# A change to a kernel

A Trainium2 kernel in Tile for eight cores. Each change is traced through the code before it is run; then its result is given, and at the end why.

## The inputs

From the reference program:

~~~python
kernel_name = 'mk_seq_postln_d1_jaxref_r4_957358'
~~~

The reference program's inputs, by name, type and shape, before any split over the cores:

~~~text
L0_attn_x: bfloat16 [16, 512, 256]
L0_attn_wq: bfloat16 [256, 256]
L0_attn_bq: bfloat16 [256]
L0_attn_wk: bfloat16 [256, 256]
L0_attn_bk: bfloat16 [256]
L0_attn_wv: bfloat16 [256, 256]
L0_attn_bv: bfloat16 [256]
L0_attn_wp: bfloat16 [256, 256]
L0_attn_bp: bfloat16 [256]
L0_ffn_gate_w: bfloat16 [32, 256]
L0_ffn_gate_up_w: bfloat16 [32, 256, 256]
L0_ffn_down_w: bfloat16 [32, 256, 128]
~~~

## The kernel

This version passes the check below.

~~~python
import numpy as np
import ml_dtypes
import concourse.bass as bass
from concourse import mybir
from concourse.kernels.custom_comms.mesh import tile_mesh_allgather_device
F32 = mybir.dt.float32
BF = mybir.dt.bfloat16
ACTF = mybir.ActivationFunctionType
ALU = mybir.AluOpType
AX = mybir.AxisListType
EPS = 1e-5
KAPPA = 0.02 * 16.0
C0 = 13.0
CAP = 64
NC = CAP // 16
Y_BUFS = 2
WARM = True
FR = 63.0 / 128.0
MAGIC = 12582912.0
F16 = mybir.dt.float16
U16 = mybir.dt.uint16
def input_shard_spec():
    return {"L0_attn_x": (("core_a", "core_b", "hbm"), None, None)}
def _tables():
    half = np.arange(8, dtype=np.float64)
    alpha = 1.0 / 10000.0 ** (2.0 * half / 16)
    ang = np.arange(512, dtype=np.float64)[None, :] * alpha[:, None]
    c, s = np.cos(ang), np.sin(ang)
    blk = np.concatenate([c, c, -s, s], 0)
    trig = np.tile(blk, (4, 1)).astype(np.float32)
    expand = np.zeros((128, 256), np.float32)
    for o in range(128):
        h, d = divmod(o, 16)
        base = (h // 4) * 128 + 32 * (h % 4)
        expand[o, base + d] = 1
        expand[o, base + 16 + (d + 8) % 16] = 1
    dq = np.zeros((128, 128), np.float32)
    dk = np.zeros((128, 128), np.float32)
    aq = np.zeros((128, 128), np.float32)
    for i in range(4):
        for d in range(16):
            for r in (d, 16 + d):
                dq[32 * i + r, 32 * i + d] = 0.25
                dk[32 * i + r, 32 * i + d] = 1
        aq[32 * i:32 * i + 32, 32 * i + 16] = -KAPPA / 16.0
    ident = np.eye(128, dtype=np.float32)
    tri = (np.arange(128)[:, None] <= np.arange(128)[None, :]).astype(np.float32)
    tristrict = (np.arange(128)[:, None] < np.arange(128)[None, :]).astype(np.float32)
    ones = np.ones((128, 128), np.float32)
    cb = np.concatenate([ident, tri, expand, dq, dk, aq, tristrict, ones], 1).astype(ml_dtypes.bfloat16)
    krow = np.zeros((128, 1), np.float32)
    krow[16::32] = 1
    p = np.arange(128)
    eoff = np.tile(np.tile(np.arange(32) * CAP + 1, 2)[None, :], (128, 1))
    mask16 = (p[:, None] // 16 == np.arange(8)[None, :])
    rsel = (p[:, None] % 16 == p[None, :] % 16)
    cf = np.concatenate([trig, krow, np.full((128, 4), -0.5), eoff, mask16, rsel], 1).astype(np.float32)
    ia = np.broadcast_to(np.arange(16)[None, :, None], (128, 16, 64)).reshape(128, -1)
    ib = np.broadcast_to(np.arange(NC)[None, :, None] - 64, (128, NC, 64)).reshape(128, -1)
    tk = np.broadcast_to(p[:, None, None] + 128 * np.arange(2)[None, :, None], (128, 2, 32)).reshape(128, -1)
    ch = np.concatenate([ia, ib, tk, rsel], 1).astype(np.float16)
    return cb, cf, ch
def kernel(tc, ins, outs):
    nc = tc.nc
    x, out = ins["L0_attn_x"], outs[0]
    cb_np, cf_np, ch_np = _tables()
    cb_d = nc.inline_tensor(cb_np, name="cb")
    cf_d = nc.inline_tensor(cf_np, name="cf")
    ch_d = nc.inline_tensor(ch_np, name="ch")
    from contextlib import ExitStack
    with ExitStack() as st:
        cp = st.enter_context(tc.tile_pool(name="cp", bufs=1))
        wk_ = st.enter_context(tc.tile_pool(name="wk", bufs=2))
        pp = st.enter_context(tc.tile_pool(name="pp", bufs=3))
        ps_s = st.enter_context(tc.tile_pool(name="ps_s", bufs=2, space=bass.MemoryType.PSUM))
        ps_m = st.enter_context(tc.tile_pool(name="ps_m", bufs=3, space=bass.MemoryType.PSUM))
        ps_y = st.enter_context(tc.tile_pool(name="ps_y", bufs=1, space=bass.MemoryType.PSUM))
        ps_a = st.enter_context(tc.tile_pool(name="ps_a", bufs=2, space=bass.MemoryType.PSUM))
        warm = cp.tile([128, 512], BF, name="warm")
        nc.vector.memset(warm[:], 0.0)
        wact = cp.tile([128, 8], BF, name="wact")
        nc.scalar.activation(wact[:], warm[:, 0:8], ACTF.Exp)
        for i in range(14):
            ps = ps_m.tile([128, 512], F32, name="mm")
            nc.tensor.matmul(ps[:], warm[:, 0:128], warm[:], start=True, stop=True)
        xT = []
        for b in range(2):
            xT.append(cp.tile([128, 2, 512], BF, name="xT%d" % b))
            if b == 0:
                nc.sync.dma_start_transpose(xT[b][:], x[b])
        cb = cp.tile([128, cb_np.shape[1]], BF, name="cbt")
        nc.scalar.dma_start(cb[:], cb_d[:, :])
        wn = {}
        for n in ("wq", "wk"):
            wn[n] = cp.tile([128, 2, 256], BF, name=n + "n")
            nc.scalar.dma_start(wn[n][:], ins["L0_attn_" + n][:, :].rearrange("(m p) c -> p m c", p=128))
        bcol = cp.tile([128, 3, 2], BF, name="bcol")
        for i, n in enumerate(("bq", "bk", "bv")):
            nc.gpsimd.dma_start(bcol[:, i, :], ins["L0_attn_" + n][:].rearrange("(m p) -> p m", p=128))
        cf = cp.tile([128, cf_np.shape[1]], F32, name="cft")
        nc.scalar.dma_start(cf[:], cf_d[:, :])
        wT = {}
        for n in ("wv", "wp"):
            wT[n] = cp.tile([128, 2, 256], BF, name=n + "T")
            nc.sync.dma_start_transpose(wT[n][:], ins["L0_attn_" + n][:, :])
        nc.sync.dma_start_transpose(xT[1][:], x[1])
        gT = cp.tile([128, 2, 32], BF, name="gT")
        nc.sync.dma_start_transpose(gT[:], ins["L0_ffn_gate_w"][:, :])
        res = cp.tile([128, 8, 256], BF, name="res")
        X = res
        for b in range(2):
            nc.scalar.dma_start(X[:, 4 * b:4 * b + 4, :], x[b].rearrange("(t p) c -> p t c", p=128))
        bpr = cp.tile([128, 256], BF, name="bpr")
        nc.gpsimd.dma_start(bpr[:], ins["L0_attn_bp"][:].unsqueeze(0).to_broadcast([128, 256]))
        ch = cp.tile([128, ch_np.shape[1]], F16, name="cht")
        nc.scalar.dma_start(ch[:], ch_d[:, :])
        guT = cp.tile([128, 2, 8192], BF, name="guT")
        dT = cp.tile([128, 1, 8192], BF, name="dT")
        for i in range(4):
            nc.sync.dma_start_transpose(guT[:, :, i * 2048:(i + 1) * 2048], ins["L0_ffn_gate_up_w"][8 * i:8 * i + 8].rearrange("e r c -> (e r) c"))
            nc.sync.dma_start_transpose(dT[:, :, i * 2048:(i + 1) * 2048], ins["L0_ffn_down_w"][8 * i:8 * i + 8].rearrange("e r c -> (e r) c"))
        o = [0]
        def cut(t, n):
            o[0] += n
            return t[:, o[0] - n:o[0]]
        ident, tri, expand, dq, dk, aq, tris, ones = [cut(cb, n) for n in (128, 128, 256, 128, 128, 128, 128, 128)]
        o[0] = 0
        trig, krow, mhalf, eoff, mask16, rsel = [cut(cf, n) for n in (512, 1, 4, 64, 8, 128)]
        o[0] = 0
        ia, ib, tk, rep16 = [cut(ch, n) for n in (1024, NC * 64, 64, 128)]
        wext = {}
        for n in ("wq", "wk"):
            wext[n] = cp.tile([128, 2, 512], BF, name=n + "x")
            for kc in range(2):
                ps = ps_m.tile([128, 512], F32, name="mm")
                for m in range(2):
                    nc.tensor.matmul(ps[:, m * 256:(m + 1) * 256], wn[n][:, m, kc * 128:(kc + 1) * 128], expand, start=True, stop=True)
                if kc == 0:
                    nc.vector.tensor_copy(wext[n][:, kc, :], ps[:])
                else:
                    nc.scalar.copy(wext[n][:, kc, :], ps[:])
        bext = cp.tile([128, 2, 4], F32, name="bext")
        for i in range(2):
            ps = ps_m.tile([128, 4], F32, name="mm")
            for g in range(4):
                nc.tensor.matmul(ps[:, g:g + 1], expand[:, (g % 2) * 128:(g % 2) * 128 + 128], bcol[:, i, g // 2:g // 2 + 1], start=True, stop=True)
            nc.vector.tensor_copy(bext[:, i, :], ps[:])
        def make_xr():
            bps = ps_m.tile([128, 256], F32, name="mm")
            for kc in range(2):
                nc.tensor.matmul(bps[:], bcol[:, 2, kc:kc + 1].to_broadcast([128, 128]), wT["wp"][:, kc, :], start=kc == 0, stop=kc == 1)
            brow = wk_.tile([128, 256], F32, name="brow", bufs=1)
            nc.vector.tensor_tensor(brow[:], bps[:], bpr[:], ALU.add)
            nc.vector.tensor_copy(BR[0:1, :], brow[0:1, :])
            bhi = wk_.tile([128, 256], BF, name="bhi", bufs=1)
            nc.vector.tensor_copy(bhi[:], brow[:])
            nc.vector.tensor_tensor(BR[32:33, :], brow[32:33, :], bhi[32:33, :], ALU.subtract)
        RL = cp.tile([128, 8, 16], F32, name="RL")
        OV = cp.tile([128, 4], F32, name="OV")
        res2 = cp.tile([128, 528], BF, name="res2")
        BR = cp.tile([128, 256], BF, name="BR")
        nc.gpsimd.memset(BR[:], 0.0)
        z = cp.tile([128, 8, 256], BF, name="z")
        zT = [xT[b][:].rearrange("p k s -> p (k s)").rearrange("p (s k) -> p s k", k=2) for b in range(2)]
        idx1 = [cp.tile([128, 8, 34], U16, name="idx1%d" % b) for b in range(4)]
        idx2 = [cp.tile([128, 2, 66], U16, name="idx2%d" % b) for b in range(4)]
        for b in range(4):
            nc.gpsimd.memset(idx1[b][:], 0)
            nc.gpsimd.memset(idx2[b][:], 0)
        def ln_stats(src):
            mv = wk_.tile([128, 2], F32, name="mv")
            bs = wk_.tile([128, 6], F32, name="bs")
            nc.vector.bn_stats(bs[:], src)
            nc.vector.bn_aggr(mv[:], bs[:])
            ve = wk_.tile([128, 1], F32, name="ve")
            nc.vector.tensor_scalar(ve[:], mv[:, 1:2], EPS, None, ALU.add)
            rs = wk_.tile([128, 1], F32, name="rs")
            nc.gpsimd.tensor_tensor(rs[:], ve[:], mhalf[:, 0:1], ALU.pow)
            return mv, rs
        def ln_apply(dst, src, mv, rs):
            nb = wk_.tile([128, 1], F32, name="nb")
            nc.vector.scalar_tensor_tensor(nb[:], mv[:, 0:1], -1.0, rs[:], ALU.mult, ALU.mult)
            nc.scalar.activation(dst, src, ACTF.Identity, scale=rs[:], bias=nb[:])
        rots, vas, prepped = {}, {}, set()
        def prep(b, safe=False):
            rot = {}
            va = wk_.tile([128, 4, 16, 17], BF, name="va")
            nc.gpsimd.memset(va[:, :, :, 16:17], 1.0)
            rots[b], vas[b] = rot, va
            for i, n in enumerate(("wq", "wk")):
                rot[n] = wk_.tile([128, 4, 512], BF, name="rot" + n)
            items = [(g, i) for g in range(4) for i in range(2)]
            qts = {}
            def proj(n_):
                g, i = items[n_]
                n = ("wq", "wk")[i]
                ps = ps_m.tile([128, 512], F32, name="mm")
                for kc in range(2):
                    nc.tensor.matmul(ps[:], wext[n][:, kc, g * 128:(g + 1) * 128], xT[b][:, kc, :], start=kc == 0, stop=kc == 1)
                qts[n_] = ps
            def mix(n_):
                g, i = items[n_]
                ps = qts[n_]
                qt = wk_.tile([128, 512], BF, name="qt", bufs=3)
                nc.vector.scalar_tensor_tensor(qt[:], ps[:], bext[:, i, g:g + 1], trig, ALU.add, ALU.mult)
                sq = None
                if i == 0 and not safe:
                    sq = wk_.tile([128, 512], BF, name="sq")
                    (nc.vector if b == 0 else nc.gpsimd).tensor_tensor(sq[:], qt[:], qt[:], ALU.mult)
                qts[n_] = (qt, sq)
            def rotate(n_):
                g, i = items[n_]
                qt, sq = qts[n_]
                ps2 = ps_m.tile([128, 512], F32, name="mm")
                if i == 0:
                    nc.tensor.matmul(ps2[:], dq, qt[:], start=True, stop=safe)
                    if not safe:
                        nc.tensor.matmul(ps2[:], aq, sq[:], start=False, stop=True)
                else:
                    nc.tensor.matmul(ps2[:], dk, qt[:], start=True, stop=True)
                qts[n_] = ps2
            def evac(n_):
                g, i = items[n_]
                ps2 = qts.pop(n_)
                if i == 0:
                    nc.scalar.copy(rot["wq"][:, g, :], ps2[:])
                else:
                    nc.scalar.activation(rot["wk"][:, g, :], ps2[:], ACTF.Identity, bias=krow)
            def vproj(t):
                ps = ps_a.tile([128, 256], F32, name="acc")
                for kc in range(2):
                    nc.tensor.matmul(ps[:], xT[b][:, kc, t * 128:(t + 1) * 128], wT["wv"][:, kc, :], start=kc == 0, stop=kc == 1)
                vps[t] = ps
            def vevac(t):
                nc.scalar.copy(va[:, t, :, 0:16], vps.pop(t)[:].rearrange("p (h d) -> p h d", d=16))
            vps = {}
            for n_ in range(11):
                if 0 <= n_ - 3:
                    evac(n_ - 3)
                if 0 <= n_ - 1 < 8:
                    mix(n_ - 1)
                if n_ < 8:
                    proj(n_)
                if 0 <= n_ - 2 < 8:
                    rotate(n_ - 2)
                if n_ % 2 == 1 and n_ < 8:
                    vproj(n_ // 2)
                elif n_ % 2 == 0 and 0 < n_ <= 8:
                    vevac(n_ // 2 - 1)
                yield
            prepped.add(b)
        ready = set()
        started, attended = set(), set()
        def attention(b, safe=False):
            rot, va = rots[b], vas[b]
            units = []
            for q in range(4):
                per = {0: 8, 1: 4, 2: 2, 3: 2}[q]
                for g0 in range(0, 4, per // 2):
                    for r0 in (0, 2):
                        hs = [4 * (g0 + g) + r0 + r for r in range(2) for g in range(per // 2)]
                        units.append((q, hs, g0 == 0 and r0 == 0, g0 + per // 2 == 4 and r0 == 2))
            yps_of = {}
            pend = []
            def scores(u):
                q, hs, _, _ = u
                per = len(hs)
                nk = q + 1
                stride = 1024 // per
                half = per // 2
                sps = [ps_s.tile([128, 512], F32, name="s") for d in range(2)]
                for d in range(2):
                    for k in range(half):
                        h = hs[d * half + k]
                        r = 32 * (h % 4)
                        for kb in range(nk):
                            o = k * stride + kb * 128
                            nc.tensor.matmul(sps[d][:, o:o + 128], rot["wk"][r:r + 32, h // 4, kb * 128:(kb + 1) * 128], rot["wq"][r:r + 32, h // 4, q * 128:(q + 1) * 128], start=True, stop=True)
                P = pp.tile([128, per, nk * 128], BF, name="P")
                for d in range(2):
                    nc.scalar.activation(P[:, d * half:(d + 1) * half, :], sps[d][:].rearrange("p (j c) -> p j c", j=half)[:, :, 0:nk * 128], ACTF.Exp, bias=-C0)
                return P
            def mask(u, P):
                q, per = u[0], len(u[1])
                nc.vector.tensor_tensor(P[:, :, q * 128:(q + 1) * 128], P[:, :, q * 128:(q + 1) * 128], tri.unsqueeze(1).to_broadcast([128, per, 128]), ALU.mult)
            def pv(u, P):
                q, hs, first, last = u
                nk = q + 1
                if first:
                    yps_of[q] = ps_y.tile([128, 16, 17], F32, name="yps")
                yps = yps_of[q]
                for j, h in enumerate(hs):
                    for kb in range(nk):
                        nc.tensor.matmul(yps[:, h, :], P[:, j, kb * 128:(kb + 1) * 128], va[:, kb, h, :], start=first and j == 0 and kb == 0, stop=kb == nk - 1, skip_group_check=True)
                if last:
                    tails.append([lambda: finish(q, yps), lambda: tail0(q), lambda: tail0b(q), lambda: tail1(q), lambda: tail1b(q), lambda: tail2(q), lambda: tail3(q), lambda: tail3b(q)])
            def finish(q, yps):
                rl = RL[:, 4 * b + q, :].unsqueeze(2)
                nc.vector.reciprocal(rl, yps[:, :, 16:17])
                ysb = wk_.tile([128, 16, 16], BF, name="ysb")
                nc.vector.tensor_tensor(ysb[:], yps[:, :, 0:16], rl.to_broadcast([128, 16, 16]), ALU.mult)
                hold[q] = ysb
            tails = []
            hold = {}
            def tail0(q):
                ysb = hold[q]
                yTp = ps_a.tile([128, 2, 128], BF, name="acc")
                for kc in range(2):
                    nc.tensor.transpose(yTp[:, kc, :], ysb[:, kc * 8:(kc + 1) * 8, :].rearrange("p h d -> p (h d)"), ident)
                hold[q] = yTp
            def tail0b(q):
                yTp = hold[q]
                yT = wk_.tile([128, 2, 128], BF, name="yT")
                nc.scalar.copy(yT[:], yTp[:])
                hold[q] = yT
            def tail1(q):
                yT = hold[q]
                pr = ps_a.tile([128, 256], F32, name="acc")
                nc.tensor.matmul(pr[:], ident, X[:, 4 * b + q, :], start=True, stop=False)
                nc.tensor.matmul(pr[:], ones, BR[:], start=False, stop=False)
                for kc in range(2):
                    nc.tensor.matmul(pr[:], yT[:, kc, :], wT["wp"][:, kc, :], start=False, stop=kc == 1)
                hold[q] = pr
            def tail1b(q):
                pr = hold[q]
                hold[q] = (pr,) + ln_stats(pr[:])
            def tail2(q):
                pr, mv, rs = hold[q]
                ln_apply(z[:, 4 * b + q, :], pr[:], mv, rs)
            def tail3(q):
                ps = ps_a.tile([128, 2, 128], BF, name="acc")
                for kc in range(2):
                    nc.tensor.transpose(ps[:, kc, :], z[:, 4 * b + q, kc * 128:(kc + 1) * 128], ident)
                hold[q] = ps
            def tail3b(q):
                ps = hold[q]
                nc.scalar.copy(zT[b][:, q * 128:(q + 1) * 128, :].rearrange("p t k -> p k t"), ps[:])
                ready.add(4 * b + q)
            def run_tail():
                run_tail_once()
                if not eactive:
                    run_tail_once()
            def run_tail_once():
                for tl in tails[:2]:
                    tl.pop(0)()
                if tails and not tails[0]:
                    tails.pop(0)
            if safe:
                for q in range(4):
                    yps = ps_y.tile([128, 16, 17], F32, name="yps")
                    nk = q + 1
                    for h in range(16):
                        r, g = 32 * (h % 4), h // 4
                        sp = ps_s.tile([128, 512], F32, name="s")
                        nc.tensor.matmul(sp[:, 0:nk * 128], rot["wq"][r:r + 32, g, q * 128:(q + 1) * 128], rot["wk"][r:r + 32, g, 0:nk * 128], start=True, stop=True)
                        nc.vector.scalar_tensor_tensor(sp[:, q * 128:nk * 128], tris, -1e30, sp[:, q * 128:nk * 128], ALU.mult, ALU.add)
                        nm = wk_.tile([128, 1], F32, name="nm")
                        nc.vector.reduce_max(nm[:], sp[:, 0:nk * 128], AX.X)
                        nc.vector.tensor_scalar(nm[:], nm[:], -1.0, None, ALU.mult)
                        P = pp.tile([128, 512], BF, name="P")
                        nc.scalar.activation(P[:, 0:nk * 128], sp[:, 0:nk * 128], ACTF.Exp, bias=nm[:])
                        pt = ps_m.tile([128, 512], BF, name="mm")
                        for kb in range(nk):
                            nc.tensor.transpose(pt[:, kb * 128:(kb + 1) * 128], P[:, kb * 128:(kb + 1) * 128], ident)
                        PT = pp.tile([128, 512], BF, name="P")
                        nc.vector.tensor_copy(PT[:, 0:nk * 128], pt[:, 0:nk * 128])
                        for kb in range(nk):
                            nc.tensor.matmul(yps[:, h, :], PT[:, kb * 128:(kb + 1) * 128], va[:, kb, h, :], start=h == 0 and kb == 0, stop=kb == nk - 1, skip_group_check=True)
                    finish(q, yps)
                    for f in (tail0, tail0b, tail1, tail1b, tail2, tail3, tail3b):
                        f(q)
                return
            pend = []
            for u in units + [None, None]:
                if pend:
                    mask(*pend[-1]) if u is not None or len(pend) == 2 else None
                if u is not None:
                    started.add(4 * b + u[0] - 1)
                    P = scores(u)
                if len(pend) == 2 or u is None:
                    pv(*pend.pop(0))
                if u is not None:
                    pend.append((u, P))
                run_tail()
                yield
            attended.add(b)
            while tails:
                run_tail()
                yield
        state = {}
        def route(u):
            b, par = u // 2, u % 2
            st_ = state[u] = {}
            zu = zT[b][:, par * 256:(par + 1) * 256, :]
            lg = ps_a.tile([128, 2, 32], F32, name="acc")
            for t in range(2):
                for kc in range(2):
                    nc.tensor.matmul(lg[:, t, :], zu[:, t * 128:(t + 1) * 128, kc], gT[:, kc, :], start=kc == 0, stop=kc == 1)
            yield
            lgs = wk_.tile([128, 2, 32], F32, name="lgs")
            nc.scalar.copy(lgs[:], lg[:])
            yield
            t8 = wk_.tile([128, 2, 8], F32, name="t8")
            sel = wk_.tile([128, 2, 32], F32, name="sel")
            M = wk_.tile([128, 2, 32], BF, name="M")
            for t in range(2):
                nc.vector.max(t8[:, t, :], lgs[:, t, :])
            for t in range(2):
                nc.vector.match_replace(sel[:, t, :], t8[:, t, :], lgs[:, t, :], -3e38)
            nc.vector.tensor_tensor(M[:], sel[:], lgs[:], ALU.not_equal)
            ls = wk_.tile([128, 2, 32], F32, name="ls")
            nc.vector.tensor_tensor(ls[:], lgs[:], t8[:, :, 0:1].to_broadcast([128, 2, 32]), ALU.subtract)
            yield
            posp = ps_a.tile([128, 64], F32, name="acc")
            nc.tensor.matmul(posp[:], tris, M[:].rearrange("p t e -> p (t e)"), start=True, stop=True)
            ex = wk_.tile([128, 2, 32], F32, name="ex")
            nc.scalar.activation(ex[:], ls[:], ACTF.Exp)
            yield
            pos = wk_.tile([128, 64], F32, name="pos")
            nc.scalar.copy(pos[:], posp[:])
            wm = wk_.tile([128, 2, 32], F32, name="wm")
            nc.vector.tensor_tensor(wm[:], ex[:], M[:], ALU.mult)
            sm = wk_.tile([128, 2], F32, name="sm")
            nc.vector.reduce_sum(sm[:], wm[:], AX.X)
            nc.vector.reciprocal(sm[:], sm[:])
            nc.vector.tensor_tensor(wm[:], wm[:], sm[:].unsqueeze(2).to_broadcast([128, 2, 32]), ALU.mult)
            yield
            c = wk_.tile([128, 64], F32, name="c")
            Mf = M[:].rearrange("p t e -> p (t e)")
            nc.vector.tensor_scalar(c[:], pos[:], 1.0 / 16, -7.5 / 16, ALU.mult, ALU.add)
            nc.vector.tensor_scalar(c[:], c[:], MAGIC, MAGIC, ALU.add, ALU.subtract)
            rm = wk_.tile([128, 64], F16, name="rm")
            nc.vector.scalar_tensor_tensor(rm[:], c[:], -16.0, pos[:], ALU.mult, ALU.add)
            cm = wk_.tile([128, 64], F16, name="cm")
            nc.vector.scalar_tensor_tensor(cm[:], Mf, -64.0, c[:], ALU.mult, ALU.add)
            junk = wk_.tile([128, 64], F32, name="junk")
            nc.vector.scalar_tensor_tensor(junk[:], pos[:], CAP - 0.5, Mf, ALU.is_gt, ALU.mult, accum_out=OV[:, u:u + 1])
            A = wk_.tile([128, 16, 64], F16, name="A")
            nc.vector.tensor_tensor(A[:], ia.rearrange("p (r e) -> p r e", r=16), rm[:].unsqueeze(1).to_broadcast([128, 16, 64]), ALU.is_equal)
            B = wk_.tile([128, NC, 64], F16, name="B")
            nc.vector.tensor_tensor(B[:], ib.rearrange("p (r e) -> p r e", r=NC), cm[:].unsqueeze(1).to_broadcast([128, NC, 64]), ALU.is_equal)
            nc.vector.tensor_tensor(B[:], B[:], tk.unsqueeze(1).to_broadcast([128, NC, 64]), ALU.mult)
            yield
            ip = ps_a.tile([16, 32, 2, NC], F32, name="acc")
            for e in range(32):
                for t in range(2):
                    nc.tensor.matmul(ip[:, e, t, :], A[:, :, t * 32 + e], B[:, :, t * 32 + e], start=e == 0 and t == 0, stop=True, skip_group_check=True)
                if e in (10, 21):
                    yield
            key = wk_.tile([128, 2, 32], F32, name="key")
            keyf = key[:].rearrange("p t e -> p (t e)")
            nc.vector.tensor_tensor(keyf, pos[:], eoff, ALU.add)
            nc.vector.scalar_tensor_tensor(key[:], wm[:], FR, key[:], ALU.mult, ALU.add)
            nc.vector.tensor_tensor(key[:], key[:], M[:], ALU.mult)
            yield
            i16 = wk_.tile([16, 64 * NC], F16, name="i16")
            nc.scalar.copy(i16[:], ip[:].rearrange("p e t c -> p (e t c)"))
            k8 = wk_.tile([128, 2, 8], F32, name="k8")
            for t in range(2):
                nc.vector.max(k8[:, t, :], key[:, t, :])
            s8 = wk_.tile([128, 2, 8], F32, name="s8")
            nc.vector.tensor_scalar(s8[:], k8[:], MAGIC, MAGIC + 1, ALU.add, ALU.subtract)
            w8 = wk_.tile([128, 2, 8], F32, name="w8")
            nc.vector.scalar_tensor_tensor(w8[:], k8[:], -1.0, s8[:], ALU.add, ALU.subtract)
            wb = wk_.tile([128, 2, 8], BF, name="wb", bufs=4)
            nc.vector.tensor_scalar(wb[:], w8[:], 0.5 / FR, None, ALU.mult)
            D = wk_.tile([128, 16, 8], F32, name="D")
            nc.vector.tensor_tensor(D[:], s8[:].rearrange("p t j -> p (t j)").unsqueeze(2).to_broadcast([128, 16, 8]), mask16.unsqueeze(1).to_broadcast([128, 16, 8]), ALU.mult)
            yield
            ipr = ps_a.tile([128, 64 * NC], F32, name="acc")
            nc.tensor.matmul(ipr[:], rep16[0:16, :], i16[:], start=True, stop=True)
            ip2 = ps_a.tile([128, 128], F32, name="acc")
            nc.tensor.matmul(ip2[:], rsel, D[:].rearrange("p a c -> p (a c)"), start=True, stop=True)
            yield
            nc.vector.tensor_copy(idx1[u][:, :, 0:32], ipr[:].rearrange("p (i c) -> p i c", c=32))
            nc.vector.tensor_copy(idx2[u][:, :, 0:64], ip2[:].rearrange("p (t c) -> p t c", t=2))
            st_["w8"] = wb
            routed.add(u)
            yield
        def new_y():
            return wk_.tile([128, 128 * CAP + 128], BF, name="y", bufs=Y_BUFS)
        routed, done, combined, eactive = set(), set(), set(), set()
        def stream_e():
            xgs, ys = {}, {}
            def gather(u, i):
                if (u, i) in xgs:
                    return
                b, par = u // 2, u % 2
                zu = zT[b][:, par * 256:(par + 1) * 256, :]
                xg = xgs[u, i] = wk_.tile([128, 516, 2], BF, name="xg", bufs=8)
                nc.gpsimd.indirect_copy(xg[:].rearrange("p s k -> p (s k)").bitcast(F32), zu.rearrange("p s k -> p (s k)").bitcast(F32), idx1[u][:, i, 0:33], i_know_this_is_slow=True)
            def gu(u, t, i):
                xi = xgs[u, i]
                gp = ps_m.tile([128, 2, 4, 64], F32, name="mm")
                if WARM:
                    nc.tensor.matmul(gp[:].rearrange("p m v s -> p (m v s)"), ident, guT[:, 0, 0:512], start=True, stop=True)
                for m in range(2):
                    for v in range(4):
                        e = 4 * i + v
                        s0 = v * 128 + t * 64
                        for kc in range(2):
                            nc.tensor.matmul(gp[:, m, v, :], guT[:, kc, e * 256 + m * 128:e * 256 + (m + 1) * 128], xi[:, s0:s0 + 64, kc], start=kc == 0, stop=kc == 1)
                th = wk_.tile([128, 4, 64], BF, name="th")
                nc.scalar.activation(th[:], gp[:, 0, :, :], ACTF.Tanh, scale=0.5)
                return gp, th
            def glu(gp, th):
                a1 = wk_.tile([128, 4, 64], BF, name="a1")
                nc.vector.scalar_tensor_tensor(a1[:], th[:], 1.0, gp[:, 0, :, :], ALU.add, ALU.mult)
                h = wk_.tile([128, 4, 64], BF, name="h", bufs=3)
                nc.vector.tensor_tensor(h[:], a1[:], gp[:, 1, :, :], ALU.mult)
                return h
            def down(u, t, i, h):
                op = ps_m.tile([128, 2, 4 * CAP], F32, name="mm")
                for m in range(2):
                    for v in range(4):
                        e = 4 * i + v
                        nc.tensor.matmul(op[:, m, v * CAP:(v + 1) * CAP], dT[:, 0, e * 256 + m * 128:e * 256 + (m + 1) * 128], h[:, v, :], start=True, stop=True)
                return op
            def store(u, t, i, op):
                dst = ys[u][:, t, 4 * i * CAP:(4 * i + 4) * CAP, :].rearrange("p s m -> p m s")
                nc.scalar.copy(dst, op[:])
            items = [(u, t, i) for u in range(4) for t in range(2) for i in range(8)]
            n = 0
            q1 = q2 = q3 = None
            while n < len(items) or q1 or q2 or q3:
                nq2 = (q1[0], glu(*q1[1])) if q1 else None
                if q3:
                    store(*q3[0], q3[1])
                    if q3[0][2] == 7:
                        done.add(q3[0][:2])
                q1 = None
                if n < len(items) and items[n][0] in routed and (items[n][0] < 2 or (items[n][0] - 2, 1) in combined):
                    u, t, i = items[n]
                    if t == 0 and i == 0:
                        yt = new_y()[:, 0:128 * CAP].rearrange("p (t s k) -> p t s k", t=2, k=2)
                        ys[u] = state[u]["y"] = yt
                    if t == 0:
                        for k in range(i, min(i + 4, 8)):
                            gather(u, k)
                    q1 = ((u, t, i), gu(u, t, i))
                    if t == 1 and u + 1 in routed and i >= 1:
                        gather(u + 1, i - 1)
                    n += 1
                    eactive.add(1)
                q3 = (q2[0], down(*q2[0], q2[1])) if q2 else None
                q2 = nq2
                yield
        def combine(u, t):
            y, w8 = state[u]["y"], state[u]["w8"]
            pace = 0 if (u, t) == (3, 1) else 3
            yg = wk_.tile([128, 2, 516, 2], BF, name="yg")
            for i in range(2):
                nc.gpsimd.indirect_copy(yg[:, i].rearrange("p s k -> p (s k)").bitcast(F32), y[:, t].rearrange("p s k -> p (s k)").bitcast(F32), idx2[u][:, t, 32 * i:32 * i + 33], i_know_this_is_slow=True)
                yield
            combined.add((u, t))
            for _ in range(pace):
                yield
            yw = wk_.tile([128, 1024, 2], BF, name="yw", bufs=1)
            po = None
            for i in range(2):
                wp_ = ps_a.tile([128, 512], F32, name="acc")
                for j in range(4):
                    nc.tensor.matmul(wp_[:, j * 128:(j + 1) * 128], w8[:, t, 4 * i + j:4 * i + j + 1].to_broadcast([128, 128]), ident, start=True, stop=True)
                yield
                nc.vector.tensor_tensor(yw[:, 512 * i:512 * i + 512, :], yg[:, i, 0:512, :], wp_[:].unsqueeze(2).to_broadcast([128, 512, 2]), ALU.mult)
            yield
            po = ps_a.tile([128, 2, 128], F32, name="acc")
            pof = po[:].rearrange("p k c -> p (k c)")
            nc.tensor.matmul(pof, ident, z[:, 2 * u + t, :], start=True, stop=False, skip_group_check=True)
            for kc in range(2):
                for j in range(8):
                    nc.tensor.matmul(po[:, kc, :], yw[:, j * 128:(j + 1) * 128, kc], ident, start=False, stop=j == 7, skip_group_check=True)
            yield
            mv, rs = ln_stats(pof)
            yield
            ln_apply(res2[:, t * 256:(t + 1) * 256] if u == 2 else res[:, 2 * u + t, :], pof, mv, rs)
            yield
        every = [nc.dram_tensor("every%d" % b, [8, 128, 1024], BF) for b in range(2)]
        mine = [nc.dram_tensor("mine%d" % b, [128, 1024], BF) for b in range(2)]
        groups = [list(range(8))]
        def send(b):
            nc.sync.dma_start(mine[b][:, :], res[:, 4 * b:4 * b + 4, :].rearrange("p t c -> p (t c)"))
            tile_mesh_allgather_device(tc, every[b][:, :, :], mine[b][:, :], replica_groups=groups)
            for r in range(8):
                eng = nc.sync if r % 2 == 0 else nc.scalar
                eng.dma_start(out[2 * r + b].rearrange("(t p) c -> p t c", p=128), every[b][r].rearrange("p (t c) -> p t c", c=256))
        land = {}
        def send_unit(u):
            if u == 2:
                land["t"] = new_y()
            n = 528 if u == 2 else 512
            o_ = 0 if u == 2 else 8 * 528
            dst = land["t"][:, o_:o_ + 8 * n].rearrange("p (r f) -> p r f", r=8)
            src = res2[:] if u == 2 else res[:, 6:8, :].rearrange("p t c -> p (t c)")
            tile_mesh_allgather_device(tc, dst, src, "R P F -> S P R F", replica_groups=groups)
            ov = out.rearrange("(r b) (s t p) c -> b s p r t c", b=2, s=2, p=128)[1, u % 2]
            for t in range(2):
                for i in range(2):
                    eng = nc.sync if i == 0 else nc.scalar
                    eng.dma_start(ov[:, 4 * i:4 * i + 4, t, :], dst[:, 4 * i:4 * i + 4, t * 256:(t + 1) * 256])
            return dst
        def local_flag():
            ok = wk_.tile([128, 128], F32, name="ok", bufs=1)
            rlf = RL[:].rearrange("p t h -> p (t h)")
            cnt = wk_.tile([128, 3], F32, name="cnt", bufs=1)
            nc.vector.tensor_scalar(ok[:], rlf, 1e30, None, ALU.is_lt)
            nc.vector.scalar_tensor_tensor(ok[:], rlf, 1e-30, ok[:], ALU.is_gt, ALU.mult, accum_out=cnt[:, 0:1])
            nc.vector.reduce_sum(cnt[:, 1:2], OV[:], AX.X)
            nc.vector.tensor_tensor(cnt[:, 2:3], cnt[:, 1:2], cnt[:, 0:1], ALU.subtract)
            nc.vector.tensor_scalar(res2[:, 512:528], cnt[:, 2:3].to_broadcast([128, 16]), -127.5, None, ALU.is_gt)
        def global_flag(dst):
            fs = wk_.tile([128, 8, 1], F32, name="fs", bufs=1)
            nc.vector.tensor_copy(fs[:], dst[:, :, 512:513])
            f1 = wk_.tile([128, 1], BF, name="f1", bufs=1)
            nc.vector.reduce_max(f1[:], fs[:].rearrange("p r o -> p (r o)"), AX.X)
            fp = ps_a.tile([128, 1], F32, name="acc")
            nc.tensor.matmul(fp[:], ones, f1[:], start=True, stop=True)
            fi = wk_.tile([128, 1], mybir.dt.int32, name="fi", bufs=1)
            nc.vector.tensor_scalar(fi[:], fp[:], 0.5, None, ALU.is_gt)
            return fi
        def safe_moe(b):
            cps = ps_m.tile([32, 512], BF, name="mm")
            for t in range(4):
                lg = ps_a.tile([128, 32], F32, name="acc")
                for kc in range(2):
                    nc.tensor.matmul(lg[:], zT[b][:, t * 128:(t + 1) * 128, kc], gT[:, kc, :], start=kc == 0, stop=kc == 1)
                lgs = wk_.tile([128, 2, 32], F32, name="lgs")
                l0, sel = lgs[:, 0, :], lgs[:, 1, :]
                nc.vector.tensor_copy(l0, lg[:])
                t8 = wk_.tile([128, 2, 8], F32, name="t8")
                nc.vector.max(t8[:, 0, :], l0)
                nc.vector.match_replace(sel, t8[:, 0, :], l0, -3e38)
                nc.vector.tensor_tensor(sel, sel, l0, ALU.not_equal)
                ex = wk_.tile([128, 2, 32], F32, name="ex")
                nc.vector.tensor_scalar(ex[:, 0, :], l0, t8[:, 0, 0:1], None, ALU.subtract)
                nc.scalar.activation(ex[:, 0, :], ex[:, 0, :], ACTF.Exp)
                nc.vector.tensor_tensor(ex[:, 0, :], ex[:, 0, :], sel, ALU.mult)
                sm = wk_.tile([128, 2], F32, name="sm")
                nc.vector.reduce_sum(sm[:, 0:1], ex[:, 0, :], AX.X)
                nc.vector.reciprocal(sm[:, 0:1], sm[:, 0:1])
                M = wk_.tile([128, 2, 32], BF, name="M")
                nc.vector.tensor_scalar(M[:, 0, :], ex[:, 0, :], sm[:, 0:1], 0.5, ALU.mult, ALU.mult)
                nc.tensor.transpose(cps[:, t * 128:(t + 1) * 128], M[:, 0, :], ident)
            cT = wk_.tile([128, 512], BF, name="qt", bufs=3)
            nc.vector.memset(cT[:], 0.0)
            nc.vector.tensor_copy(cT[0:32, :], cps[:])
            yt = new_y()
            accf = yt[:, 0:2048].bitcast(F32)
            accb = yt[:, 2048:3072]
            nc.vector.memset(accf, 0.0)
            for e in range(32):
                gu_ = []
                for m in range(2):
                    p_ = ps_m.tile([128, 512], F32, name="mm")
                    for kc in range(2):
                        nc.tensor.matmul(p_[:], guT[:, kc, e * 256 + m * 128:e * 256 + (m + 1) * 128], zT[b][:, :, kc], start=kc == 0, stop=kc == 1)
                    gu_.append(p_)
                wp_ = ps_a.tile([128, 512], F32, name="acc")
                nc.tensor.matmul(wp_[:], ident[:, e:e + 1].to_broadcast([128, 128]), cT[:], start=True, stop=True)
                h = pp.tile([128, 512], BF, name="P")
                nc.scalar.activation(h[:], gu_[0][:], ACTF.Tanh, scale=0.5)
                nc.vector.scalar_tensor_tensor(h[:], h[:], 1.0, gu_[0][:], ALU.add, ALU.mult)
                nc.vector.tensor_tensor(h[:], h[:], gu_[1][:], ALU.mult)
                nc.vector.tensor_tensor(h[:], h[:], wp_[:], ALU.mult)
                for m in range(2):
                    op = ps_s.tile([128, 512], F32, name="s")
                    nc.tensor.matmul(op[:], dT[:, 0, e * 256 + m * 128:e * 256 + (m + 1) * 128], h[:], start=True, stop=True)
                    nc.vector.tensor_tensor(accf[:, m * 512:(m + 1) * 512], accf[:, m * 512:(m + 1) * 512], op[:], ALU.add)
            nc.vector.tensor_copy(accb, accf)
            for t in range(4):
                ps = ps_a.tile([128, 256], F32, name="acc")
                nc.tensor.matmul(ps[:], ident, z[:, 4 * b + t, :], start=True, stop=False, skip_group_check=True)
                for kc in range(2):
                    nc.tensor.matmul(ps[:, kc * 128:(kc + 1) * 128], accb[:, kc * 512 + t * 128:kc * 512 + (t + 1) * 128], ident, start=False, stop=True, skip_group_check=True)
                mv, rs = ln_stats(ps[:])
                ln_apply(res[:, 4 * b + t, :], ps[:], mv, rs)
        def recompute():
            for b in range(2):
                nc.sync.dma_start(res[:, 4 * b:4 * b + 4, :], x[b].rearrange("(t p) c -> p t c", p=128))
                ps = ps_m.tile([128, 2, 512], BF, name="mm")
                for t in range(4):
                    for kc in range(2):
                        nc.tensor.transpose(ps[:, kc, t * 128:(t + 1) * 128], res[:, 4 * b + t, kc * 128:(kc + 1) * 128], ident)
                nc.vector.tensor_copy(xT[b][:], ps[:])
                drain(prep(b, safe=True))
                drain(attention(b, safe=True))
                safe_moe(b)
            for b in range(2):
                send(b)
        def drain(*gens, fast=None):
            gens = list(gens)
            while gens:
                for g_ in list(gens):
                    try:
                        next(g_)
                        if g_ is fast and not eactive:
                            next(g_)
                    except StopIteration:
                        gens.remove(g_)
        def stream_a():
            yield from attention(0)
            while 1 not in prepped:
                yield
            yield from attention(1)
        def stream_p():
            while 1 not in started:
                yield
            yield from prep(1)
        def stream_r():
            for u in range(4):
                while not {2 * u, 2 * u + 1} <= ready:
                    yield
                if u == 1:
                    nc.sync.dma_start(every[0][0][:, 0:2], cb[:, 0:2])
                yield from route(u)
        flagged, finished = [], set()
        def stream_c(t):
            for u in range(4):
                while (u, t) not in done or (t == 1 and (u, 0) not in combined):
                    yield
                yield from combine(u, t)
                finished.add((u, t))
                if {(u, 0), (u, 1)} <= finished:
                    if u == 1:
                        send(0)
                    elif u == 2:
                        local_flag()
                        flagged.append(send_unit(2))
                    elif u == 3:
                        send_unit(3)
        drain(prep(0))
        make_xr()
        r_ = stream_r()
        drain(stream_a(), stream_e(), stream_p(), r_, stream_c(0), stream_c(1), fast=r_)
        fi = global_flag(flagged[0])
        bad = nc.values_load(fi[0:1, 0:1], min_val=0, max_val=1)
        with tc.If(bad > 0):
            recompute()
~~~

## The check

Each version is built for the chip and then run in the instruction-level simulator with its race detector on. The run must end, and the outputs must be finite and agree with the reference within bounds. A version can fail by a data race, a semaphore race, a deadlock, NaN or inf, wrong values, a read of memory that it has not written, or a refusal by the build. The simulator fills memory that was never written with NaN and refuses most reads of bytes that still belong to an earlier tile. Tile gives a tile its slot at its first write; tiles of one tag take their slots in the order in which the code first writes them, while other ready work may be reordered; a deadlock over slots is found when the kernel is built.

## Change 1, to the kernel above

~~~diff
--- before.py
+++ after.py
@@ -14,7 +14,7 @@
 CAP = 64
 NC = CAP // 16
 Y_BUFS = 2
-WARM = True
+WARM = False
 FR = 63.0 / 128.0
 MAGIC = 12582912.0
 F16 = mybir.dt.float16
@@ -489,92 +489,112 @@
                 zu = zT[b][:, par * 256:(par + 1) * 256, :]
                 xg = xgs[u, i] = wk_.tile([128, 516, 2], BF, name="xg", bufs=8)
                 nc.gpsimd.indirect_copy(xg[:].rearrange("p s k -> p (s k)").bitcast(F32), zu.rearrange("p s k -> p (s k)").bitcast(F32), idx1[u][:, i, 0:33], i_know_this_is_slow=True)
-            def gu(u, t, i):
-                xi = xgs[u, i]
-                gp = ps_m.tile([128, 2, 4, 64], F32, name="mm")
+            def gu(u, k):
+                xi = xgs[u, k // 2]
+                gp = ps_m.tile([128, 2, 2, 128], F32, name="mm")
                 if WARM:
                     nc.tensor.matmul(gp[:].rearrange("p m v s -> p (m v s)"), ident, guT[:, 0, 0:512], start=True, stop=True)
                 for m in range(2):
-                    for v in range(4):
-                        e = 4 * i + v
-                        s0 = v * 128 + t * 64
+                    for v in range(2):
+                        e = 2 * k + v
+                        s0 = (e % 4) * 128
                         for kc in range(2):
-                            nc.tensor.matmul(gp[:, m, v, :], guT[:, kc, e * 256 + m * 128:e * 256 + (m + 1) * 128], xi[:, s0:s0 + 64, kc], start=kc == 0, stop=kc == 1)
-                th = wk_.tile([128, 4, 64], BF, name="th")
+                            nc.tensor.matmul(gp[:, m, v, :], guT[:, kc, e * 256 + m * 128:e * 256 + (m + 1) * 128], xi[:, s0:s0 + 128, kc], start=kc == 0, stop=kc == 1)
+                th = wk_.tile([128, 2, 128], BF, name="th")
                 nc.scalar.activation(th[:], gp[:, 0, :, :], ACTF.Tanh, scale=0.5)
                 return gp, th
             def glu(gp, th):
-                a1 = wk_.tile([128, 4, 64], BF, name="a1")
+                a1 = wk_.tile([128, 2, 128], BF, name="a1")
                 nc.vector.scalar_tensor_tensor(a1[:], th[:], 1.0, gp[:, 0, :, :], ALU.add, ALU.mult)
-                h = wk_.tile([128, 4, 64], BF, name="h", bufs=3)
+                h = wk_.tile([128, 2, 128], BF, name="h", bufs=3)
                 nc.vector.tensor_tensor(h[:], a1[:], gp[:, 1, :, :], ALU.mult)
                 return h
-            def down(u, t, i, h):
-                op = ps_m.tile([128, 2, 4 * CAP], F32, name="mm")
+            def down(u, k, h):
+                op = ps_m.tile([128, 2, 2, 2, CAP], F32, name="mm")
                 for m in range(2):
-                    for v in range(4):
-                        e = 4 * i + v
-                        nc.tensor.matmul(op[:, m, v * CAP:(v + 1) * CAP], dT[:, 0, e * 256 + m * 128:e * 256 + (m + 1) * 128], h[:, v, :], start=True, stop=True)
+                    for v in range(2):
+                        e = 2 * k + v
+                        nc.tensor.matmul(op[:, m, :, v, :], dT[:, 0, e * 256 + m * 128:e * 256 + (m + 1) * 128], h[:, v, :].rearrange("p (t s) -> p t s", t=2), start=True, stop=True)
                 return op
-            def store(u, t, i, op):
-                dst = ys[u][:, t, 4 * i * CAP:(4 * i + 4) * CAP, :].rearrange("p s m -> p m s")
-                nc.scalar.copy(dst, op[:])
-            items = [(u, t, i) for u in range(4) for t in range(2) for i in range(8)]
+            def store(u, k, op):
+                for t in range(2):
+                    dst = ys[u][:, t, 2 * k * CAP:(2 * k + 2) * CAP, :].rearrange("p s m -> p m s")
+                    nc.scalar.copy(dst, op[:, :, t, :, :].rearrange("p m v s -> p m (v s)"))
+            items = [(u, k) for u in range(4) for k in range(16)]
             n = 0
             q1 = q2 = q3 = None
             while n < len(items) or q1 or q2 or q3:
                 nq2 = (q1[0], glu(*q1[1])) if q1 else None
                 if q3:
                     store(*q3[0], q3[1])
-                    if q3[0][2] == 7:
-                        done.add(q3[0][:2])
+                    if q3[0][1] == 15:
+                        done.add(q3[0][0])
                 q1 = None
-                if n < len(items) and items[n][0] in routed and (items[n][0] < 2 or (items[n][0] - 2, 1) in combined):
-                    u, t, i = items[n]
-                    if t == 0 and i == 0:
-                        yt = new_y()[:, 0:128 * CAP].rearrange("p (t s k) -> p t s k", t=2, k=2)
-                        ys[u] = state[u]["y"] = yt
-                    if t == 0:
-                        for k in range(i, min(i + 4, 8)):
-                            gather(u, k)
-                    q1 = ((u, t, i), gu(u, t, i))
-                    if t == 1 and u + 1 in routed and i >= 1:
-                        gather(u + 1, i - 1)
+                if n < len(items) and items[n][0] in routed and (items[n][0] < 2 or items[n][0] - 2 in combined):
+                    u, k = items[n]
+                    if k == 0:
+                        ys[u] = state[u]["y"] = new_y()[:, 0:128 * CAP].rearrange("p (t s k) -> p t s k", t=2, k=2)
+                    for i in range(k // 2, min(k // 2 + 4, 8)):
+                        gather(u, i)
+                    q1 = ((u, k), gu(u, k))
+                    if u + 1 in routed and k >= 9 and k % 2 == 1:
+                        gather(u + 1, (k - 9) // 2)
                     n += 1
                     eactive.add(1)
                 q3 = (q2[0], down(*q2[0], q2[1])) if q2 else None
                 q2 = nq2
                 yield
-        def combine(u, t):
+        def combine(u):
             y, w8 = state[u]["y"], state[u]["w8"]
-            pace = 0 if (u, t) == (3, 1) else 3
-            yg = wk_.tile([128, 2, 516, 2], BF, name="yg")
-            for i in range(2):
-                nc.gpsimd.indirect_copy(yg[:, i].rearrange("p s k -> p (s k)").bitcast(F32), y[:, t].rearrange("p s k -> p (s k)").bitcast(F32), idx2[u][:, t, 32 * i:32 * i + 33], i_know_this_is_slow=True)
-                yield
-            combined.add((u, t))
-            for _ in range(pace):
-                yield
-            yw = wk_.tile([128, 1024, 2], BF, name="yw", bufs=1)
-            po = None
-            for i in range(2):
+            pace = 0 if u == 3 else 2
+            ygs, wps = {}, {}
+            def fetch(t, i):
+                if i == 0:
+                    ygs[t] = wk_.tile([128, 2, 516, 2], BF, name="yg")
+                nc.gpsimd.indirect_copy(ygs[t][:, i].rearrange("p s k -> p (s k)").bitcast(F32), y[:, t].rearrange("p s k -> p (s k)").bitcast(F32), idx2[u][:, t, 32 * i:32 * i + 33], i_know_this_is_slow=True)
+            def spread(t, i):
                 wp_ = ps_a.tile([128, 512], F32, name="acc")
                 for j in range(4):
                     nc.tensor.matmul(wp_[:, j * 128:(j + 1) * 128], w8[:, t, 4 * i + j:4 * i + j + 1].to_broadcast([128, 128]), ident, start=True, stop=True)
-                yield
-                nc.vector.tensor_tensor(yw[:, 512 * i:512 * i + 512, :], yg[:, i, 0:512, :], wp_[:].unsqueeze(2).to_broadcast([128, 512, 2]), ALU.mult)
-            yield
-            po = ps_a.tile([128, 2, 128], F32, name="acc")
-            pof = po[:].rearrange("p k c -> p (k c)")
-            nc.tensor.matmul(pof, ident, z[:, 2 * u + t, :], start=True, stop=False, skip_group_check=True)
-            for kc in range(2):
-                for j in range(8):
-                    nc.tensor.matmul(po[:, kc, :], yw[:, j * 128:(j + 1) * 128, kc], ident, start=False, stop=j == 7, skip_group_check=True)
-            yield
-            mv, rs = ln_stats(pof)
-            yield
-            ln_apply(res2[:, t * 256:(t + 1) * 256] if u == 2 else res[:, 2 * u + t, :], pof, mv, rs)
-            yield
+                wps[i] = wp_
+            def weigh(t, i, yw):
+                nc.vector.tensor_tensor(yw[:, 512 * i:512 * i + 512, :], ygs[t][:, i, 0:512, :], wps[i][:].unsqueeze(2).to_broadcast([128, 512, 2]), ALU.mult)
+            fetch(0, 0)
+            if u == 3:
+                fetch(0, 1)
+                fetch(1, 0)
+                fetch(1, 1)
+                combined.add(u)
+            else:
+                yield
+                fetch(0, 1)
+            for _ in range(pace):
+                yield
+            for t in range(2):
+                yw = wk_.tile([128, 1024, 2], BF, name="yw", bufs=1)
+                spread(t, 0)
+                if t == 0 and u != 3:
+                    fetch(1, 0)
+                yield
+                weigh(t, 0, yw)
+                spread(t, 1)
+                yield
+                weigh(t, 1, yw)
+                if t == 0 and u != 3:
+                    fetch(1, 1)
+                    combined.add(u)
+                yield
+                po = ps_a.tile([128, 2, 128], F32, name="acc")
+                pof = po[:].rearrange("p k c -> p (k c)")
+                nc.tensor.matmul(pof, ident, z[:, 2 * u + t, :], start=True, stop=False, skip_group_check=True)
+                for kc in range(2):
+                    for j in range(8):
+                        nc.tensor.matmul(po[:, kc, :], yw[:, j * 128:(j + 1) * 128, kc], ident, start=False, stop=j == 7, skip_group_check=True)
+                yield
+                mv, rs = ln_stats(pof)
+                yield
+                ln_apply(res2[:, t * 256:(t + 1) * 256] if u == 2 else res[:, 2 * u + t, :], pof, mv, rs)
+                yield
         every = [nc.dram_tensor("every%d" % b, [8, 128, 1024], BF) for b in range(2)]
         mine = [nc.dram_tensor("mine%d" % b, [128, 1024], BF) for b in range(2)]
         groups = [list(range(8))]
@@ -693,7 +713,7 @@
                 for g_ in list(gens):
                     try:
                         next(g_)
-                        if g_ is fast and not eactive:
+                        if g_ is fast:
                             next(g_)
                     except StopIteration:
                         gens.remove(g_)
@@ -714,24 +734,22 @@
                     nc.sync.dma_start(every[0][0][:, 0:2], cb[:, 0:2])
                 yield from route(u)
         flagged, finished = [], set()
-        def stream_c(t):
+        def stream_c():
             for u in range(4):
-                while (u, t) not in done or (t == 1 and (u, 0) not in combined):
+                while u not in done:
                     yield
-                yield from combine(u, t)
-                finished.add((u, t))
-                if {(u, 0), (u, 1)} <= finished:
-                    if u == 1:
-                        send(0)
-                    elif u == 2:
-                        local_flag()
-                        flagged.append(send_unit(2))
-                    elif u == 3:
-                        send_unit(3)
+                yield from combine(u)
+                if u == 1:
+                    send(0)
+                elif u == 2:
+                    local_flag()
+                    flagged.append(send_unit(2))
+                elif u == 3:
+                    send_unit(3)
         drain(prep(0))
         make_xr()
         r_ = stream_r()
-        drain(stream_a(), stream_e(), stream_p(), r_, stream_c(0), stream_c(1), fast=r_)
+        drain(stream_a(), stream_e(), stream_p(), r_, stream_c(), fast=r_)
         fi = global_flag(flagged[0])
         bad = nc.values_load(fi[0:1, 0:1], min_val=0, max_val=1)
         with tc.If(bad > 0):
~~~

### Trace

1. The hunks, in order.
- `WARM = False`: drops one matmul per `gu` into tag `mm`.
- `gu`/`glu`: item becomes (u, k), two experts by 128 columns; `gp`, `th`, `a1`, `h` reshaped.
- `down`/`store`: `op` becomes [p, m, t, v, s]; two copies per store into `ys[u]`.
- Item loop: 16 items per unit; `done` and `combined` are keyed by u; the gather schedule moves.
- `combine(u)`: one generator for both t; `yg`, `yw`, `acc`, `idx2` reordered.
- `drain`: the fast generator always steps twice.
- `stream_c`: one stream; the sends follow each unit.

2. Does `gp` lean on the removed warm matmul? `gp` is [128, 2, 2, 128] fp32, 512 columns, 2048 bytes, one bank. The four (m, v) pairs each write 128 columns, so all 512 are written. Each pair runs kc=0 with `start=kc == 0` and then kc=1 before the next pair. The Trainium skill's PSUM page says such a first matmul clears the bank's written-bits but no data, so a closed pair keeps its sums and no open pair is cut. The warm matmul added nothing that survived.

3. Do the columns of `xi` match the experts? In `route`, `ip` is [16, 32, 2, NC] with NC=4, so each expert has 2*4*16 = 128 gathered slots, t=0 first. The old start was `v * 128 + t * 64`. Now k=0 gives e=0,1, s0=0,128; k=7 gives i=3, e=14,15, e%4=2,3, s0=256,384; k=15 gives i=7, e=30,31, s0=256,384. The end, 384+128=512, lies inside 516. `h[:, v, :]` is therefore (t, s), as `rearrange("p (t s) -> p t s", t=2)` assumes.

4. Is the strided output of `down` sound? `op[:, m, :, v, :]` has two runs of 64 columns, 128 apart, matching the [2, 64] rhs. `op` totals 2*2*2*64 = 512 columns, one bank. Every matmul is a complete group, so later clearing harms nothing. In `store`, (v s) merges, since v steps 64 and s counts 64; the source is [128, 2, 128]. The destination `2 * k * CAP:(2 * k + 2) * CAP` is 128 slots, transposed to [128, 2, 128]. At k=15 it covers 1920..2047. Slot number is e*64+s, agreeing with `eoff`. Across 16 items every byte of `y` read through `idx2` is written for both t.

5. `done.add(q3[0][0])` follows both copies of k=15, so every gather in `combine(u)` is recorded after all writes of `y`. Tile then orders it by data.

6. Can the `xg` slots (8) lock? Unit 0: k=0 gathers 0..3, k=2 adds 4, k=4 adds 5, k=6 adds 6, k=8 adds 7. At k=9, `gather(u + 1, 0)` takes a slot whose readers k=0,1 are earlier. k=11, 13, 15 bring i=1, 2, 3. The next unit at k=2 gathers i=4, freed by old k=8,9. If u+1 becomes routed only at k=15, i=3 is taken first and 0..2 at the next k=0, when old 0..3 have long been read. The dictionary test prevents a second gather. Every wait points backward.

7. `y` has two slots. Unit 2 starts only with `items[n][0] - 2 in combined`; `combined.add(0)` comes after `fetch(1, 1)`, the last read of `y(0)`. Units 0 and 1 fill the slots; 2 follows 0; 3 follows 1. `land` is taken after all of `combine(2)`, so it can inherit unit 2's slot. If it came before unit 3's first store, it would inherit unit 1's and unit 3 would inherit unit 2's, both already read. Neither order forms a cycle. `land` needs 8*528 + 8*512 = 8320 elements, the tile's exact width.

8. `yg` has two slots: unit u takes t=0 and t=1, and the next `fetch(0, 0)` waits for `weigh(0, 1)`, traced earlier. With u=3 all four fetches come first but still make two tiles. `yw` has one slot: t=1's `weigh` waits for t=0's `po` matmuls, which precede `spread(1, 0)`.

9. Could `acc` (two slots) cycle with yields between write and read? A `wp_` waits for `weigh`, which needs only `yg`, `yw` and its own `wp_`; `po` needs `yw`, `z`, then stats. The readers of `lg`, `posp`, `ip`, `ipr`, `ip2` and the tail tiles depend only on earlier `acc` tiles. A third tile stalls at its first write while the older reader runs on another engine. `ip` is held longer, but the matmuls filling it use `A` and `B`, complete beforehand. No path leads back.

10. Does `local_flag` read `OV[:, 3:4]` before `route(3)` writes it? By rounds: with attention(1) beginning at round a, its 22 score units put the last `pv` at about a+23 and `ready` 7 at about a+31. Route at two steps per round writes `OV` by about a+35. Unit 2 cannot be routed before about a+15, needs 16 items plus two drain rounds, and `combine(2)` takes over ten more, so the flag comes no earlier than about a+45, and unit 1's own items push it later. All `RL` columns are written by about a+24. Column 3 is written first in the trace, and Tile orders the read.

11. Can the Python loops stall? `stream_e` waits for `routed` and `combined`, `stream_c` for `done`; `combine(0)` needs only unit 0, `combine(1)` only unit 1, and route never waits on combine. `eactive` still governs only the tails. In `drain`, a second `next` raising StopIteration falls in the same try and removes the generator once.

12. Are the sends complete? `send(0)` runs after `combine(1)`, itself after `combine(0)`, so `res[:, 0:4]` is whole. At u=2 both `res2` halves and the flag precede `send_unit(2)`; at u=3, `res[:, 6:8]` is written. `X` is `res`: attention read each block before `z`, hence before `combine` overwrites it. The marker DMA to `every[0]` still precedes `send(0)`, since unit 1 must be routed first.

13. Operand rules: `weigh` reads one PSUM input and one SBUF input; PSUM writes remain fp32; Pool's gathers touch SBUF only. The reshaped tiles keep their sizes, and the eight banks stay 2+3+1+2.

14. Weighing: no fault was found. The riskiest new access is the gather of `y` now that both t-halves come from one store; `done.add(q3[0][0])` after the k=15 copies closes it. What remains is slot scheduling under the changed interleaving, for which no backward cycle appears. The forecast is a pass.

Verdict before the run: it passes the check (chance of passing: 85 in 100).

### Result

The version passed the check.

## Why change 1 passed

A near version deadlocked:

~~~text
concourse.bass_interp.DeadlockException: Deadlock detected!
Tile yw_3893 (needed by I-3905, InstTensorTensor from kernel.py::564) is waiting for a slot of tag 'yw' (without tag= or offset=, a tile's tag is its name) of pool 'wk' (bufs=1); all of that tag's slots are held by yw_3887.
Tile acc_3913 (needed by I-3914, InstMatmult from kernel.py::568) is waiting for a slot of tag 'acc' (without tag= or offset=, a tile's tag is its name) of pool 'ps_a' (bufs=2); all of that tag's slots are held by acc_3894, acc_3906.
If the tiles on a line above must be live at the same time, raise bufs= for their tag or give some of them another tag.
[cut]
~~~

From that version to this one:

~~~diff
--- before.py
+++ after.py
@@ -529,7 +529,7 @@
                     store(*q3[0], q3[1])
                     if q3[0][1] == 15:
-                        done.update({(q3[0][0], 0), (q3[0][0], 1)})
+                        done.add(q3[0][0])
                 q1 = None
-                if n < len(items) and items[n][0] in routed and (items[n][0] < 2 or (items[n][0] - 2, 1) in combined):
+                if n < len(items) and items[n][0] in routed and (items[n][0] < 2 or items[n][0] - 2 in combined):
                     u, k = items[n]
                     if k == 0:
@@ -545,34 +545,55 @@
                 q2 = nq2
                 yield
-        def combine(u, t):
+        def combine(u):
             y, w8 = state[u]["y"], state[u]["w8"]
-            pace = 0 if (u, t) == (3, 1) else 3
-            yg = wk_.tile([128, 2, 516, 2], BF, name="yg")
-            for i in range(2):
-                nc.gpsimd.indirect_copy(yg[:, i].rearrange("p s k -> p (s k)").bitcast(F32), y[:, t].rearrange("p s k -> p (s k)").bitcast(F32), idx2[u][:, t, 32 * i:32 * i + 33], i_know_this_is_slow=True)
-                yield
-            combined.add((u, t))
-            for _ in range(pace):
-                yield
-            yw = wk_.tile([128, 1024, 2], BF, name="yw", bufs=1)
-            po = None
-            for i in range(2):
+            pace = 0 if u == 3 else 2
+            ygs, wps = {}, {}
+            def fetch(t, i):
+                if i == 0:
+                    ygs[t] = wk_.tile([128, 2, 516, 2], BF, name="yg")
+                nc.gpsimd.indirect_copy(ygs[t][:, i].rearrange("p s k -> p (s k)").bitcast(F32), y[:, t].rearrange("p s k -> p (s k)").bitcast(F32), idx2[u][:, t, 32 * i:32 * i + 33], i_know_this_is_slow=True)
+            def spread(t, i):
                 wp_ = ps_a.tile([128, 512], F32, name="acc")
                 for j in range(4):
                     nc.tensor.matmul(wp_[:, j * 128:(j + 1) * 128], w8[:, t, 4 * i + j:4 * i + j + 1].to_broadcast([128, 128]), ident, start=True, stop=True)
-                yield
-                nc.vector.tensor_tensor(yw[:, 512 * i:512 * i + 512, :], yg[:, i, 0:512, :], wp_[:].unsqueeze(2).to_broadcast([128, 512, 2]), ALU.mult)
-            yield
-            po = ps_a.tile([128, 2, 128], F32, name="acc")
-            pof = po[:].rearrange("p k c -> p (k c)")
-            nc.tensor.matmul(pof, ident, z[:, 2 * u + t, :], start=True, stop=False, skip_group_check=True)
-            for kc in range(2):
-                for j in range(8):
-                    nc.tensor.matmul(po[:, kc, :], yw[:, j * 128:(j + 1) * 128, kc], ident, start=False, stop=j == 7, skip_group_check=True)
-            yield
-            mv, rs = ln_stats(pof)
-            yield
-            ln_apply(res2[:, t * 256:(t + 1) * 256] if u == 2 else res[:, 2 * u + t, :], pof, mv, rs)
-            yield
+                wps[i] = wp_
+            def weigh(t, i, yw):
+                nc.vector.tensor_tensor(yw[:, 512 * i:512 * i + 512, :], ygs[t][:, i, 0:512, :], wps[i][:].unsqueeze(2).to_broadcast([128, 512, 2]), ALU.mult)
+            fetch(0, 0)
+            if u == 3:
+                fetch(0, 1)
+                fetch(1, 0)
+                fetch(1, 1)
+                combined.add(u)
+            else:
+                yield
+                fetch(0, 1)
+            for _ in range(pace):
+                yield
+            for t in range(2):
+                yw = wk_.tile([128, 1024, 2], BF, name="yw", bufs=1)
+                spread(t, 0)
+                if t == 0 and u != 3:
+                    fetch(1, 0)
+                yield
+                weigh(t, 0, yw)
+                spread(t, 1)
+                yield
+                weigh(t, 1, yw)
+                if t == 0 and u != 3:
+                    fetch(1, 1)
+                    combined.add(u)
+                yield
+                po = ps_a.tile([128, 2, 128], F32, name="acc")
+                pof = po[:].rearrange("p k c -> p (k c)")
+                nc.tensor.matmul(pof, ident, z[:, 2 * u + t, :], start=True, stop=False, skip_group_check=True)
+                for kc in range(2):
+                    for j in range(8):
+                        nc.tensor.matmul(po[:, kc, :], yw[:, j * 128:(j + 1) * 128, kc], ident, start=False, stop=j == 7, skip_group_check=True)
+                yield
+                mv, rs = ln_stats(pof)
+                yield
+                ln_apply(res2[:, t * 256:(t + 1) * 256] if u == 2 else res[:, 2 * u + t, :], pof, mv, rs)
+                yield
         every = [nc.dram_tensor("every%d" % b, [8, 128, 1024], BF) for b in range(2)]
         mine = [nc.dram_tensor("mine%d" % b, [128, 1024], BF) for b in range(2)]
@@ -714,22 +735,20 @@
                 yield from route(u)
         flagged, finished = [], set()
-        def stream_c(t):
+        def stream_c():
             for u in range(4):
-                while (u, t) not in done or (t == 1 and (u, 0) not in combined):
+                while u not in done:
                     yield
-                yield from combine(u, t)
-                finished.add((u, t))
-                if {(u, 0), (u, 1)} <= finished:
-                    if u == 1:
-                        send(0)
-                    elif u == 2:
-                        local_flag()
-                        flagged.append(send_unit(2))
-                    elif u == 3:
-                        send_unit(3)
+                yield from combine(u)
+                if u == 1:
+                    send(0)
+                elif u == 2:
+                    local_flag()
+                    flagged.append(send_unit(2))
+                elif u == 3:
+                    send_unit(3)
         drain(prep(0))
         make_xr()
         r_ = stream_r()
-        drain(stream_a(), stream_e(), stream_p(), r_, stream_c(0), stream_c(1), fast=r_)
+        drain(stream_a(), stream_e(), stream_p(), r_, stream_c(), fast=r_)
         fi = global_flag(flagged[0])
         bad = nc.values_load(fi[0:1, 0:1], min_val=0, max_val=1)
~~~

The riskiest place is `combine`, where `yw` has one slot and `acc` two. `yield from combine(u)` in a single `stream_c()` runs t=0 to the end, `po` included, before t=1 takes its `yw` and its first `wp_`. No `wp_` waiting for `yw` can then hold a slot that the other half's `po` needs.

The near version marked both halves done together and ran two `combine` generators. The instruction ids fit unit 3, where `pace = 0 if (u, t) == (3, 1) else 3` lets t=1 overtake t=0 (counting one number for each tile and each instruction from `yw_3887` gives exactly `yw_3893`, `acc_3894`, I-3905, `acc_3906`, `acc_3913` and I-3914). By that count `yw_3887` is t=1's. `yw_3893` is t=0's, and its first write, I-3905, waits for `yw_3887`. That tile is freed only by t=1's `po` matmuls; their tile `acc_3913` (I-3914) waits for `acc`. Both `acc` slots, `acc_3894` and `acc_3906`, are t=0's two `wp_` tiles, whose readers need `yw_3893`. The ring is closed.

The deciding rule is the message's: a tile waits while its tag's slots are held. The version before the change kept two streams, but `if q3[0][2] == 7:` marked t=0 and t=1 eight items apart.

On a chip. No chip run of this version is shown, and a pass in the simulator leaves that open.

The trace in hindsight. The forecast was right. Step 8 decided it: t=0's `po` matmuls precede `spread(1, 0)`, and with that order step 9's "No path leads back" holds. Recounted: 22 score units, 8320 elements in `land`, slots 1920 to 2047 at k=15, and the `xg` order all agree with the code. Step 10 is one round short: an item's `store` comes three rounds after its `gu`, not two, which only moves the flag later. Step 13's "PSUM writes remain fp32" holds for the changed code alone, since `tail0` and `tail3` still transpose into BF tiles in PSUM. The weighing named the `y` gather as the riskiest access, whereas the near run points to `yw` against `acc`. The pass settles the open doubt over slot scheduling under the changed interleaving.

To carry over. When generators that share a one-slot tag and a two-slot PSUM tag are merged or started together, list which tile each holds while it waits for the other tag, and include a special pace that lets the later half overtake the earlier.
